# A change to a kernel

A Trainium2 kernel in raw Bass. Each change is traced through the code before it is run; then its result is given, and at the end why.

## The inputs

From the reference program:

~~~python
kernel_name = 'mk_adaln_d2_jaxref_r8_f3e6c4'
~~~

The reference program's inputs, by name, type and shape:

~~~text
L0_attn_x: float32 [1, 2048, 256]
L0_attn_Wq: float32 [256, 256]
L0_attn_Wk: float32 [256, 16]
L0_attn_Wv: float32 [256, 16]
L0_attn_Wo: float32 [256, 256]
L0_attn_bo: float32 [256]
L0_ffn_gate_weight: float32 [8, 256]
L0_ffn_wi: float32 [8, 256, 1024]
L0_ffn_wo: float32 [8, 1024, 256]
L0_c: float32 [1, 256]
L0_wmod: float32 [256, 1536]
L1_attn_W_in: float32 [256, 768]
L1_attn_b_in: float32 [768]
L1_attn_W_out: float32 [256, 256]
L1_attn_b_out: float32 [256]
L1_attn_gamma: float32 [256]
L1_attn_beta: float32 [256]
L1_ffn_gate_w: float32 [8, 256]
L1_ffn_w1: float32 [8, 512, 256]
L1_ffn_w2: float32 [8, 256, 512]
L1_ffn_w3: float32 [8, 512, 256]
L1_c: float32 [1, 256]
L1_wmod: float32 [256, 1536]
~~~

## The kernel

This version passes the check below. Parts that the changes do not touch are left out, as marked.

~~~python
import concourse.bass as bass
from concourse import mybir
from contextlib import ExitStack
FP = mybir.dt.float32
BF = mybir.dt.bfloat16
U32 = mybir.dt.uint32
ALU = mybir.AluOpType
ACT = mybir.ActivationFunctionType
AX = mybir.AxisListType
P = 128
T = 2048
D = 256
NT = T // P
KH = D // P
H, HD = 16, 16
GH = 4
NG = H // GH
QC = 512
NC = T // QC
TQ = QC // P
MODS = 6
SA, CA, GA, SB, CB, GB = range(MODS)
# ... lines 23 to 42 left out
    def step(ins):
        count[0] += 1
        ins.then_inc(sem, 1)
        eng.wait_ge(sem, count[0])
# ... lines 47 to 49 left out
def ln_stats(nc, dve, step, k, q, var_ready):
    tiles = range(TQ * q, TQ * (q + 1))
    for i in tiles:
        last = nc.vector.bn_stats(k.stats[:, i, :], k.x[:, i, :])
    step(last)
    for i in tiles:
        last = nc.vector.bn_aggr(k.mv[:, i, :], k.stats[:, i, :])
    step(last)
    nc.vector.tensor_scalar_add(k.var[:, TQ * q:TQ * (q + 1)], k.mv[:, TQ * q:TQ * (q + 1), 1],
                                EPS).then_inc(var_ready, 1)
def ln_tile_stats(nc, dve, step, k, i, var_ready):
    q = i // TQ
    last = nc.vector.bn_stats(k.stats[:, i, :], k.x[:, i, :])
    if i % TQ == TQ - 1:
# ... lines 64 to 67 left out
        nc.vector.tensor_scalar_add(k.var[:, TQ * q:TQ * (q + 1)], k.mv[:, TQ * q:TQ * (q + 1), 1],
                                    EPS).then_inc(var_ready, 1)
def ln_rstd(nc, pool, k, q, var_ready, rstd_ready):
    pool.wait_ge(var_ready, q + 1)
    s = slice(TQ * q, TQ * (q + 1))
    nc.gpsimd.tensor_tensor(k.rstd[:, s], k.var[:, s], k.mhalf[:, s], ALU.pow).then_inc(rstd_ready, 1)
def ln_apply(nc, dve, step, k, q, scale, shift, rstd_ready, h_ready):
    if rstd_ready is not None:
        dve.wait_ge(rstd_ready, q + 1)
    for i in range(TQ * q, TQ * (q + 1)):
        last = nc.vector.tensor_scalar(k.h[:, i, :], k.x[:, i, :], k.mv[:, i, 0:1], k.rstd[:, i:i + 1],
# ... lines 79 to 82 left out
    nc.vector.tensor_tensor(hq, hq, bcast(shift, TQ), ALU.add).then_inc(h_ready, 1)
def ln_bias(nc, dve, k, q, rstd_ready, bias_ready):
    if rstd_ready is not None:
        dve.wait_ge(rstd_ready, q + 1)
    s = slice(TQ * q, TQ * (q + 1))
    nc.vector.scalar_tensor_tensor(k.nbias[:, s], k.mv[:, s, 0], -1.0, k.rstd[:, s],
                                   ALU.mult, ALU.mult).then_inc(bias_ready, 1)
def ln_normal(nc, act, k, q, bias_ready, norm_ready):
    act.wait_ge(bias_ready, q + 1)
    for i in range(TQ * q, TQ * (q + 1)):
        last = nc.scalar.activation(k.h[:, i, :], k.x[:, i, :], ACT.Identity, bias=k.nbias[:, i:i + 1],
                                    scale=k.rstd[:, i:i + 1])
    last.then_inc(norm_ready, 1)
def ln_modulate(nc, dve, step, k, q, scale, shift, norm_ready, h_ready):
# ... lines 97 to 99 left out
    nc.vector.tensor_tensor(hq, hq, bcast(shift, TQ), ALU.add).then_inc(h_ready, 1)
def transpose_quarter(nc, k, src, q, banks):
    out = []
    for half in range(KH):
        for i in range(TQ):
            last = nc.tensor.transpose(banks[half][:, P * i:P * (i + 1)],
# ... lines 106 to 120 stand in the diff
    chunks, pairs = [], []
    for s, (c, g) in enumerate(groups):
        rows = [(hs, qt) for hs in range(GH) for qt in range(TQ * c, TQ * (c + 1))]
        for n, (hs, qt) in enumerate(rows):
            if c >= PAIRED and n % 2 == 0:
                pairs.append([(s,) + row for row in rows[n:n + 2]])
            for ck in range(c >= PAIRED, c + 1):
                chunks.append((s, hs, qt, ck, (len(pairs) - 1, n % 2) if c >= PAIRED and ck == 1 else None))
    start = [min(u for u, (t, kt) in enumerate(units) if t == s) for s in range(len(groups))]
    upto = [sum(ch[0] <= s for ch in chunks) for s in range(len(groups))]
    NU = len(units)
    due = [(-1, PRE)] + [(start[s] - 1 - MARGIN, upto[s]) for s in range(len(groups)) if upto[s] > PRE]
    due.append((NU - 1, len(chunks)))
    issued = [0] * NU
# ... lines 135 to 137 left out
    for u in range(NU - 2, -1, -1):
        issued[u] = max(issued[u], issued[u + 1] - 5)
    ready = [PRE] + issued
    order = (("A", 0), ("A", 1), ("B", 0), ("A", 2), ("B", 1), ("C", 0), ("A", 3), ("B", 2), ("C", 1), ("B", 3),
             ("C", 2), ("C", 3))
# ... lines 143 to 149 stand in the diff
    pre, n = [], 0
    for c in range(NC):
        for count in EARLY.get(c, ()):
# ... lines 153 to 165 stand in the diff
            first_use.setdefault(ch[4][0], min(u for u in range(NU) if issued[u] > n))
    per_unit, halves, k = [], [], 0
    for u in range(NU + 1):
        mine = [("P", n) for n in range(ready[u], ready[u + 1])] if u < NU else []
        first = len(entries)
        entries += mine + extras[u]
        copies = []
        while k < len(pairs) and first_use[k] <= u + 1:
            copies.append(k)
            k += 1
        if u < NU:
            halves += [("E", u, 0), ("E", u, 1)] + [("K", m) for m in copies]
        per_unit.append((list(range(first, first + len(mine))), list(range(first + len(mine), len(entries))), copies))
    assert k == len(pairs)
    return groups, units, chunks, pairs, halves, start, upto, entries, len(pre), per_unit
def phase_front(nc, k, a, sem, sb):
    groups, units, chunks, pairs, halves, start, upto, entries, NPRE, per_unit = front_schedule()
    at = {e: r for r, e in enumerate(entries)}
    place = {e: h for h, e in enumerate(halves)}
    last_of = {c: max(s for s, (cc, g) in enumerate(groups) if cc == c) for c in range(NC)}
    NU, NS = len(units), len(groups)
    diags = {u: n for n, u in enumerate(u for u, (s, kt) in enumerate(units) if kt >= TQ * groups[s][0])}
    last_unit = {start[s + 1] - 1 if s + 1 < NS else NU - 1: s for s in range(NS)}
    NROWDMA = 8
    ctx = ExitStack()
    with ctx:
        sc = [ctx.enter_context(nc.psum_tensor(f"f_s{s}", [P, 2, QC], FP)) for s in range(2)]
        ring = [ctx.enter_context(nc.psum_tensor(f"f_r{s}", [P, QC], FP)) for s in range(RING)]
        ot = ctx.enter_context(nc.psum_tensor("f_o", [P, QC], FP))
        pj = [sc[1][:, 0, :], sc[1][:, 1, :], ot[:, :]]
        wq, wo = sb("wq", [P, KH, D]), sb("wo", [P, KH, D])
        wqd = sb("wq_by_d", [P, KH, D])
        wk1, wk, wv = sb("wk1", [P, KH, HD]), sb("wk_rep", [P, KH, P]), sb("wv", [P, KH, HD])
        bo, kpart = sb("bo", [P, D]), sb("kpart", [P, 4])
# ... lines 200 to 206 stand in the diff
        ks, vaug = sb("ks", [P, T], BF), sb("vaug", [P, NT, 32])
        qs = sb("qs", [P, NC, H, QC], BF)
        minus = sb("minus", [P, 3, P], BF)
        prob = sb("prob", [P, 2, GH, QC])
# ... lines 211 to 219 stand in the diff
        onT = spare[:, 2 * D:4 * D].rearrange("p (s t n) -> p s t n", s=2, t=KH)
        ZW = E * CAP // P * DW // 2
        zeros = wmod[:, 1, :, :].rearrange("p t n -> p (t n)")[:, 0:ZW]
        marks = sb("marks", [P, 3, E * CAP // P], U32)
# ... lines 224 to 233 left out
        q_in = [sem(f"f_q_in{c}") for c in range(NC)]
        q_rest = sem("f_q_rest")
        ring_done, ring_used = sem("f_ring_done"), [sem(f"f_ring_used{b}") for b in range(RING)]
        gates_ready, wo_ready, bias_added = sem("f_gates_ready"), sem("f_wo_ready"), sem("f_bias_added")
        s_done, e_done, masked = sem("f_s_done"), sem("f_e_done"), sem("f_masked")
        pv_done, o_copied = sem("f_pv_done"), sem("f_o_copied")
        rows_ready, rows_in = sem("f_rows_ready"), [sem(f"f_rows_in{s}") for s in range(NS)]
        zero_set, zeroed, marks_set, marked = sem("f_zero_set"), sem("f_zeroed"), sem("f_marks_set"), sem("f_marked")
        var2_ready, rstd2_ready = sem("f_var2_ready"), sem("f_rstd2_ready")
        block = ctx.enter_context(nc.Block())
        def bank(r):
            return ring[r % RING]
        def uses(r):
            return r // RING + 1
        @block.tensor
        def _(pe):
            def free(r):
                if r >= RING:
                    pe.wait_ge(ring_used[r % RING], uses(r) - 1)
            def turn(c):
# ... lines 254 to 256 left out
                for half in range(KH):
                    for i in range(TQ):
                        last = nc.tensor.transpose(sc[0][:, half, P * i:P * (i + 1)],
                                                   xh[:, c % 2, i, P * half:P * (half + 1)], k.ident[:, :])
# ... lines 261 to 269 left out
            def take_away(c, step, j):
                pe.wait_ge(part_done, 9 * c + 3 * step + j + 1)
                piece = ks[:, QC * c:QC * (c + 1)] if j == 2 else parts[:, c % 2, step, j, :]
                nc.tensor.matmul(pj[j], minus[:, 1 + step if j == 2 else 0, :], piece, start=False, stop=True,
                                 skip_group_check=True).then_inc(pj_done, 1)
            def vals(r, c):
                free(r)
                pe.wait_ge(hT_ready, 2 * c + 2)
                for i in range(TQ):
                    for t in range(KH):
                        last = nc.tensor.matmul(bank(r)[:, HD * i:HD * (i + 1)], hT[:, c % 2, t, P * i:P * (i + 1)],
                                                wv[:, t, :], start=(t == 0), stop=(t == KH - 1))
# ... lines 282 to 292 stand in the diff
                c, g = groups[s]
                pe.wait_ge(part_done, 9 * (c + 1))
                pe.wait_ge(q_in[c], 16 * QLOADS)
                if c == 0 and g:
                    pe.wait_ge(q_rest, 16 * QLOADS)
            def maxima_product(dst, s, hs, qt, ck, w):
                c, g = groups[s]
                for j in range(4):
                    q0 = P * (qt % TQ) + 32 * j
                    last = nc.tensor.matmul(dst[32 * j:32 * (j + 1), :], qs[0:KROWS, c, GH * g + hs, q0:q0 + 32],
                                            ks[0:KROWS, QC * ck:QC * ck + w], start=True, stop=True,
# ... lines 304 to 308 left out
            def first_pass(r, n):
# ... lines 310 to 312 left out
                w = (qt % TQ + 1) * P if diag else QC
                free(r)
                if n == 0 or chunks[n - 1][0] != s:
                    queries(s)
# ... lines 317 to 325 stand in the diff
                ra = at[("A", i)]
                pe.wait_ge(ring_used[ra % RING], uses(ra))
                for t in range(KH):
                    last = nc.tensor.transpose(bank(r)[:, P * t:P * (t + 1)], on[:, i % 2, P * t:P * (t + 1)], k.ident[:, :])
                last.then_inc(ring_done, 1)
            def out_project(r, i):
                free(r)
                rb = at[("B", i)]
                pe.wait_ge(ring_used[rb % RING], uses(rb))
                pe.wait_ge(wo_ready, 2)
                for t in range(KH):
                    last = nc.tensor.matmul(bank(r)[:, 0:D], onT[:, i % 2, t, :], wo[:, t, :],
                                            start=(t == 0), stop=(t == KH - 1))
                last.then_inc(ring_done, 1)
            def entry(r):
                kind, n = entries[r]
                {"V": vals, "M": mod_rows, "P": first_pass, "A": out_turn, "B": norm_turn, "C": out_project}[kind](r, n)
            def scores(u, pair):
# ... lines 344 to 348 left out
                for i in range(2):
                    for j in range(4):
                        k0 = P * kt + 32 * j
                        last = nc.tensor.matmul(sc[h % 2][32 * j:32 * (j + 1), i, off:QC], ks[0:KALL, k0:k0 + 32],
                                                qs[0:KALL, c, GH * g + 2 * pair + i, off:QC],
                                                start=True, stop=True, tile_position=(0, 32 * j))
                last.then_inc(s_done, 1)
            def values(u):
# ... lines 357 to 363 left out
                if kt == 0 and s:
                    pe.wait_ge(o_copied, s)
                for j in range(GH):
                    last = nc.tensor.matmul(ot[32 * j:32 * (j + 1), off:QC], vaug[:, kt, :],
                                            prob[:, u % 2, j, off:QC], start=(kt == 0), stop=(kt == TQ * (c + 1) - 1),
# ... lines 369 to 372 left out
            for m in range(2):
                for half in range(KH):
                    for t in range(KH):
                        last = nc.tensor.matmul(ot[:, 2 * m + half:2 * m + half + 1],
                                                wmod[:, 0, t, D * m + P * half:D * m + P * (half + 1)],
# ... lines 378 to 404 left out
            for r in range(at[("V", NC - 1)] + 1, NPRE):
                entry(r)
            pe.wait_ge(part_done, 9 * NC)
            for u, (s, kt) in enumerate(units):
                mine, more, copies = per_unit[u]
# ... lines 410 to 421 left out
            values(NU - 1)
            for r in per_unit[NU][1]:
                entry(r)
        @block.scalar
        def _(act):
# ... lines 427 to 430 left out
            nc.scalar.activation(silu_c[:, :, :, :].rearrange("p l t n -> p (l t) n"),
                                 last_bcast(c_col[:, :, :].rearrange("p l t -> p (l t)"), P),
                                 ACT.Silu).then_inc(silu_done, 1)
            def copy_turned(c):
                if c >= 2:
                    act.wait_ge(ring_done, at[("V", c - 2)] + 1)
# ... lines 437 to 440 left out
            def piece(c, step, j):
                act.wait_ge(pj_done, 9 * c + 3 * step + j + 1)
                if j == 2:
                    nc.scalar.activation(ks[:, QC * c:QC * (c + 1)], pj[2], ACT.Identity, bias=kpart[:, 3:4],
                                         scale=kpart[:, 0:1]).then_inc(part_done, 1)
                else:
                    if c >= 2:
# ... lines 448 to 457 stand in the diff
                               bank(r)[:, 0:D]).then_inc(ring_used[r % RING], 1)
            def entry(r):
                kind, n = entries[r]
                if kind == "M":
                    copy_mod(r, n)
                if kind == "B":
                    copy_norm(r, n)
            def copy_out(s):
# ... lines 466 to 472 stand in the diff
                               wq[:, t, :].rearrange("p (h d) -> p d h", d=HD)).then_inc(wqd_ready, 1)
            act.wait_ge(col_ready, 2)
            act.wait_ge(const_in, 16 * 2)
            copy_turned(0)
            for c in range(NC):
                for j in range(3):
                    piece(c, 0, j)
                if c + 1 < NC:
                    copy_turned(c + 1)
                for step in range(1, 3):
                    for j in range(3):
                        piece(c, step, j)
            for r in range(NPRE):
                entry(r)
            for u, (s, kt) in enumerate(units):
# ... lines 488 to 491 left out
                for pair in range(2):
                    h = place[("E", u, pair)]
                    act.wait_ge(s_done, h + 1)
                    nc.scalar.activation(prob[:, u % 2, 2 * pair:2 * pair + 2, off:QC], sc[h % 2][:, :, off:QC],
# ... lines 496 to 498 left out
                for r in per_unit[u][0] + per_unit[u][1]:
                    entry(r)
            copy_out(NS - 1)
            for r in per_unit[NU][1]:
                entry(r)
        @block.vector
        def _(dve):
# ... lines 506 to 509 left out
            def normal(c):
# ... lines 511 to 513 left out
                for i in range(TQ):
                    n = TQ * c + i
                    last = nc.vector.tensor_scalar(xh[:, c % 2, i, :], k.x[:, n, :], k.mv[:, n, 0:1], k.rstd[:, n:n + 1],
                                                   ALU.subtract, ALU.mult)
                last.then_inc(xh_ready, 1)
            def copy_v(r, c):
# ... lines 520 to 537 stand in the diff
                t = qt % TQ
                w = (t + 1) * P if ck == c else QC
                dve.wait_ge(ring_done, r + 1)
                if ck == c:
                    nc.vector.tensor_tensor_reduce(unread[:, r % RING, 0:w], bank(r)[:, 0:w], causal[:, QC - w:QC], 1.0, NEG,
                                                   ALU.add, ALU.max, mpart[:, s % 2, hs, t, ck:ck + 1]).then_inc(ring_used[r % RING], 1)
                else:
                    nc.vector.reduce_max(mpart[:, s % 2, hs, t, ck:ck + 1], bank(r)[:, 0:w], AX.X).then_inc(ring_used[r % RING], 1)
                if n + 1 == upto[s]:
                    for m in range(max(0, r - RING + 1), r + 1):
                        dve.wait_ge(ring_used[m % RING], uses(m))
# ... lines 549 to 553 left out
            def normalise(r, i):
                dve.wait_ge(ring_done, r + 1)
                heads = bank(r)[:, :].rearrange("p (h d) -> p h d", d=32)
                step(nc.vector.reciprocal(inv[:, i % 2, :], heads[:, :, HD]))
                nc.vector.tensor_tensor(on[:, i % 2, :].rearrange("p (h d) -> p h d", d=HD), heads[:, :, 0:HD],
                                        last_bcast(inv[:, i % 2, :], HD), ALU.mult).then_inc(ring_used[r % RING], 1)
            def add_out(r, i):
                dve.wait_ge(ring_done, r + 1)
                dve.wait_ge(bias_added, i // TQ + 1)
                nc.vector.tensor_tensor(k.x[:, i, :], k.x[:, i, :], bank(r)[:, 0:D], ALU.add).then_inc(ring_used[r % RING], 1)
                dve.wait_ge(ring_used[r % RING], uses(r))
                ln_tile_stats(nc, dve, step, k, i, var2_ready)
            def entry(r):
                kind, n = entries[r]
# ... lines 568 to 571 left out
                if kind == "A":
                    normalise(r, n)
                if kind == "C":
# ... lines 575 to 582 left out
            nc.vector.tensor_copy(modcol[:, 0, :], ot[:, 0:KH]).then_inc(col_ready, 1)
            nc.vector.tensor_scalar_add(modcol[:, 1, :], ot[:, KH:2 * KH], 1.0).then_inc(col_ready, 1)
            normal(1)
            stats(2)
            stats(3)
            normal(2)
            normal(3)
            dve.wait_ge(causal_set, 2)
# ... lines 591 to 598 stand in the diff
                entry(r)
            dve.wait_ge(rstd2_ready, NC)
        @block.sync
        def _(sp):
            for layer, col in enumerate((a.L0_c, a.L1_c)):
                sp.dma_start(c_col[:, layer, :], col.rearrange("a (t p) -> p (a t)", p=P),
                             allow_slow_non_contiguous=True).then_inc(c_in, 16)
            wm = [w.rearrange("(t p) n -> p t n", p=P) for w in (a.L0_wmod, a.L1_wmod)]
            sp.dma_start(wmod[:, 0, :, 0:512], wm[0][:, :, 0:512]).then_inc(wmod_in[0], 16)
# ... lines 608 to 612 left out
            sp.dma_start(wmod[:, 0, :, 512:MODS * D], wm[0][:, :, 512:MODS * D]).then_inc(wmod_in[1], 16)
            sp.dma_start(wmod[:, 1, :, :], wm[1]).then_inc(wmod_in[2], 16)
# ... lines 615 to 619 left out
            def load_queries(c, h0, h1, landed):
                for part in range(3):
                    sp.wait_ge(spilled[part], 16 * (c + 1))
                src = k.q_dram[c, :, :, :].rearrange("s (d h) n -> (s d) (h n)", d=HD)[:, QC * h0:QC * h1]
                dst = qs[:, c, :, :].rearrange("r h n -> r (h n)")[:, QC * h0:QC * h1]
                for row, count in ((0, 3 * HD), (3 * HD, 3 * HD), (6 * HD, HD)):
                    sp.dma_start(dst[row:row + count, :], src[0:count, :]).then_inc(landed, 16)
# ... lines 627 to 632 left out
                            .rearrange("o h (t b r) -> o (h t) b r", b=4, r=32)[:, :, b, :]
                        sp.dma_start(dst, m2t[32 * b + NT * part:32 * b + NT * (part + 1), s, :]).then_inc(rows_in[s], 16)
            spill(0)
            load_queries(0, 0, GH, q_in[0])
# ... lines 637 to 653 stand in the diff
                    with nc.allow_non_contiguous_dma(reason="7680 numbers, off the critical path"):
                        for n in range(3):
                            sp.dma_start(side[:, :, n, 0], marks[:, n, :].bitcast(FP)).then_inc(marked, 16)
            sp.wait_ge(marked, 16 * 3)
        @block.gpsimd
        def _(pool):
            step = stepper(pool, pool_step, [0])
            nc.gpsimd.memset(k.mhalf[:, :], -0.5).then_inc(half_set, 1)
            step(nc.gpsimd.memset(k.ident[:, :], 0.0))
            nc.gpsimd.affine_select(out=k.ident[:, :], in_=k.ident[:, :], compare_op=ALU.not_equal, fill=1.0,
                                    base=0, pattern=[[-1, P]], channel_multiplier=1).then_inc(ident_set, 1)
            pool.wait_ge(half_set, 1)
            ln_rstd(nc, pool, k, 0, var1_ready, rstd1_ready)
            pool.wait_ge(ident_set, 1)
            pool.wait_ge(const_in, 16 * 2)
            nc.gpsimd.tensor_scalar(minus[:, 0, :], k.ident[:, :], -1.0, None, ALU.mult).then_inc(minus_set, 1)
            for n in range(1, 3):
                nc.gpsimd.tensor_scalar(minus[:, n, :], k.ident[:, :], kpart[:, n:n + 1], None, ALU.mult).then_inc(minus_set, 1)
            for c in range(1, NC):
                ln_rstd(nc, pool, k, c, var1_ready, rstd1_ready)
# ... lines 674 to 676 left out
            nc.gpsimd.memset(causal[:, :], 0.0).then_inc(causal_set, 1)
            pool.wait_ge(causal_set, 1)
            nc.gpsimd.affine_select(out=causal[:, QC - P:QC], in_=causal[:, QC - P:QC], compare_op=ALU.is_ge, fill=NEG,
                                    base=0, pattern=[[-1, P]], channel_multiplier=1).then_inc(causal_set, 1)
# ... lines 681 to 693 stand in the diff
                pool.wait_ge(xh_ready, NC)
                for t in range(KH):
                    nc.gpsimd.tensor_tensor(wo[:, t, :], wo[:, t, :], k.mod[:, 0, GA, :], ALU.mult).then_inc(wo_ready, 1)
                nc.gpsimd.tensor_tensor(bo[:, :], bo[:, :], k.mod[:, 0, GA, :], ALU.mult).then_inc(done, 1)
# ... lines 698 to 718 stand in the diff
                        pool.wait_ge(e_done, place[("E", u, pair)] + 1)
# ... lines 720 to 727 stand in the diff
    sp.dma_start(k.wo_e[:, s, :, :], a.L0_ffn_wo[e, :, :].rearrange("(t p) n -> p t n", p=P)).then_inc(k.w_in0[s], 16)
MIX_LOADS = 8
def load_mix(sp, k, a):
# ... lines 731 to 740 left out
def phase_router(nc, k, a, sem, layer, gate_w):
    ctx = ExitStack()
    L = f"r{layer}_"
    with ctx:
        def sb(name, shape, dt=FP):
            return ctx.enter_context(nc.sbuf_tensor(L + name, shape, dt))
        rows = Named()
        rows.x, rows.mv, rows.rstd, rows.nbias, rows.h = k.x, k.mv, k.rstd, k.nbias, k.h
        if layer == 0:
# ... lines 750 to 754 left out
        tp = [[ctx.enter_context(nc.psum_tensor(f"{L}tp{s}{t}", [P, QC], FP)) for t in range(KH)] for s in range(2)]
# ... lines 756 to 759 left out
        hT = sb("hT", [P, 2, KH, QC]) if layer == 0 else k.hT1[:, :].rearrange("p (s t n) -> p s t n", s=2, t=KH)
        plT = ctx.enter_context(nc.psum_tensor(L + "plT", [P, QC], FP))
        lT = sb("lT", [P, 2, QC])
# ... lines 763 to 927 left out
        def _(act):
# ... lines 929 to 936 left out
            def copy_logit(q):
# ... lines 938 to 940 left out
                nc.scalar.copy(lT[0:E, q % 2, :], plT[0:E, :]).then_inc(lT_ready, 1)
            for q in range(NC):
                if q >= 2:
                    act.wait_ge(lT_done, q - 1)
                for half in range(KH):
                    act.wait_ge(tp_done, 2 * q + half + 1)
                    nc.scalar.copy(hT[:, q % 2, half, :], tp[q % 2][half][:, :]).then_inc(hT_ready, 1)
# ... lines 948 to 964 left out
        def _(dve):
# ... lines 966 to 975 left out
            dve.wait_ge(iota_ready, 3 if layer == 0 else 6)
# ... lines 977 to 1009 left out
            if layer == 0:
                step(ts(tmp[1][:, :, :], rank[:, :, :], float(CAP), None, ALU.is_lt))
                step(tt(tmp[1][:, :, :], tmp[1][:, :, :], one_hot[0][:, :, :], ALU.mult))
                kept = small[0]
# ... lines 1014 to 1023 left out
            else:
# ... lines 1025 to 1045 left out
                dve.sem_inc(inv_ready, 1)
# ... lines 1047 to 1120 left out
def phase_experts0(nc, k, a, sem):
# ... lines 1122 to 1124 left out
    with ctx:
# ... lines 1126 to 1143 left out
        o_copied = sem("p5_o_copied")
# ... lines 1145 to 1170 left out
        def _(pe):
# ... lines 1172 to 1181 left out
            def expert(i, s, more):
# ... lines 1183 to 1194 left out
                for r, (r0, rn) in enumerate(RT):
                    b = (3 * s + r) % 2
                    pe.wait_ge(o_copied, e * 3 + r + 1)
# ... lines 1198 to 1215 left out
        def _(act):
            act.sem_inc(gelu_done, 2)
            with act.Fori(0, E // 2) as i:
                for s in range(2):
# ... lines 1220 to 1222 left out
                    nc.scalar.copy(rowsT[:, s, 1, :], pt[1][:, :]).then_inc(rowsT_ready, 1)
# ... lines 1224 to 1227 left out
        def _(dve):
            dve.sem_inc(o_copied, 2)
            def pair(i, first):
                for s in range(2):
# ... lines 1232 to 1234 left out
                    for r, (r0, rn) in enumerate(RT):
                        dve.wait_ge(o_done, e * 3 + r + 1)
                        if rn == P:
                            nc.vector.scalar_tensor_tensor(outr[:, s, r, :], po[(3 * s + r) % 2][:, :],
                                                           rows[:, s, r, D + 1:D + 2], k.mod[:, 0, GB, :],
                                                           ALU.mult, ALU.mult).then_inc(o_copied, 1)
                        else:
                            nc.vector.scalar_tensor_tensor(outr[:, s, r, 0:P], po[(3 * s + r) % 2][:, 0:P],
                                                           side[:, s, 1:2], gb2[:, :],
                                                           ALU.mult, ALU.mult).then_inc(o_copied, 1)
            for t in range(KH):
                rn = RT[2][1]
                nc.vector.tensor_copy(gb2[rn * t:rn * (t + 1), :],
                                      k.mod[rn * t:rn * (t + 1), 0, GB, P * t:P * (t + 1)]).then_inc(gb_ready, 1)
# ... lines 1249 to 1253 left out
        def _(pool):
            for e in range(E):
                s = e % 2
                for r, (r0, rn) in enumerate(RT):
                    pool.wait_ge(o_copied, e * 3 + r + 1 + 2)
                    if rn == P:
                        nc.gpsimd.indirect_dma_start(
                            out=k.sum0, out_offset=bass.IndirectOffsetOnAxis(ap=rows[:, s, r, D:D + 1].bitcast(U32), axis=0),
                            in_=outr[:, s, r, :], in_offset=None, compute_op=ALU.add).then_inc(stored[s], 16)
                    else:
                        nc.gpsimd.indirect_dma_start(
                            out=halves, out_offset=bass.IndirectOffsetOnAxis(ap=side[:, s, 0:1].bitcast(U32), axis=0),
                            in_=outr[:, s, r, 0:P], in_offset=None, compute_op=ALU.add).then_inc(stored[s], 16)
            for s in range(2):
                pool.wait_ge(stored[s], 16 * STORES * (E // 2))
def phase_mix(nc, k, a, sem):
    ctx = ExitStack()
    with ctx:
        def sb(name, shape, dt=FP):
            return ctx.enter_context(nc.sbuf_tensor("m_" + name, shape, dt))
        def ps(name, shape):
            return ctx.enter_context(nc.psum_tensor("m_" + name, shape, FP))
# ... lines 1276 to 1299 left out
        A = sb("A", [P, KH])
# ... lines 1301 to 1303 left out
        rstd2 = sb("rstd2", [P, NT])
# ... lines 1305 to 1307 left out
        inner.var, inner.rstd, inner.mhalf, inner.nbias = var2, rstd2, k.mhalf, nbias2
        x_in = [sem(f"m_x_in{q}") for q in range(NC)]
        var_ready, rstd_ready = sem("m_var_ready"), sem("m_rstd_ready")
        var2_ready, rstd2_ready = sem("m_var2_ready"), sem("m_rstd2_ready")
# ... lines 1312 to 1335 left out
        def _(pool):
# ... lines 1337 to 1349 left out
            def token_weights(q):
                pool.wait_ge(norm_ready, 2 * TQ * (q + 1))
                s = slice(TQ * q, TQ * (q + 1))
                nc.gpsimd.tensor_tensor(inv_n[:, s, :].rearrange("p i s -> p (i s)"),
                                        norm2[:, s, :].rearrange("p i s -> p (i s)"),
                                        k.mhalf[:, 0:2 * TQ], ALU.pow).then_inc(inv_ready, 1)
                pool.wait_ge(inv_ready, q + 1)
                nc.gpsimd.tensor_tensor(w_tok[:, s, 0], inv_n[:, s, 0], inv_n[:, s, 1], ALU.mult).then_inc(w_ready, 1)
            def add_gated(q):
# ... lines 1359 to 1362 left out
                nc.gpsimd.tensor_tensor(quarter(k.x, q), quarter(k.x, q), quarter(k.h, q), ALU.add).then_inc(hb_ready, 1)
# ... lines 1364 to 1385 left out
        def _(dve):
# ... lines 1387 to 1420 left out
            gate = k.mod[:, 1, GA, :]
# ... lines 1422 to 1445 left out
            for i in range(TQ, NT):
                products(i)
                if i == 2 * TQ - 1:
                    tt(w_out[:, :, :], w_out[:, :, :], bcast(gate, KH), ALU.mult).then_inc(wout_ready, 1)
                    tt(b_out[:, :], b_out[:, :], gate, ALU.mult).then_inc(wout_ready, 1)
# ... lines 1451 to 1464 left out
            nc.vector.tensor_scalar(A[:, :], pAt[:, :], 0.25, 0.5, ALU.mult, ALU.add).then_inc(A_ready, 1)
            dve.wait_ge(A_ready, 1)
            dve.wait_ge(wout_ready, 3)
            nc.vector.tensor_scalar(w_sc[:, 0, :], w_out[:, 0, :], A[:, 0:1], None, ALU.mult).then_inc(wsc_ready, 1)
# ... lines 1469 to 1471 left out
            tt(b_all[:, :], pbc, b_out[:, :], ALU.add).then_inc(wc_ready, 1)
            dve.wait_ge(wc_ready, 2)
            for i in range(NT):
                if i % TQ == 0:
                    q = i // TQ
                    dve.wait_ge(hb_ready, q + 1)
                    tt(quarter(k.x, q), quarter(k.x, q), bcast(b_all[:, :], TQ), ALU.add).then_inc(sum_ready, 1)
                    dve.wait_ge(sum_ready, q + 1)
                dve.wait_ge(y_done, i + 1)
                tt(k.x[:, i, :], k.x[:, i, :], pk[i % 2][:, :], ALU.add).then_inc(y_used, 1)
# ... lines 1482 to 1488 left out
        def _(act):
# ... lines 1490 to 1511 left out
            nc.scalar.copy(wqT[:, :, :].rearrange("p t n -> p (t n)"), pwc[:, :]).then_inc(wqT_ready, 1)
# ... lines 1513 to 1530 left out
            nc.scalar.activation(w_sc[:, 1, :], w_out[:, 1, :], ACT.Copy, scale=A[:, 1:2]).then_inc(wsc_ready, 1)
# ... lines 1532 to 1601 left out
def phase_experts1(nc, k, a, sem, out):
    FT = F1 // P
    ctx = ExitStack()
    with ctx:
# ... lines 1606 to 1608 left out
        py = [ctx.enter_context(nc.psum_tensor(f"e1_y{s}", [P, D], FP)) for s in range(2)]
# ... lines 1610 to 1697 left out
        def _(act):
            def rows(i, s):
                b = 2 * i + s
                act.wait_ge(t_done, b + 1)
                nc.scalar.copy(xT[:, s, :, :], px[:, :, :]).then_inc(xT_ready, 1)
# ... lines 1703 to 1708 left out
            def gate_weights(i, s):
                e = act.value_load(k.block_expert[0:1, bass.ds(2 * i + s, 1)], min_val=0, max_val=E - 1)
                nc.scalar.copy(wg[:, s, :], k.w1T[:, e, 0, :]).then_inc(wg_ready, 1)
# ... lines 1712 to 1729 left out
        def _(dve):
            def gate(b):
# ... lines 1732 to 1752 left out
            nc.vector.tensor_tensor(w_part[:, :], w_part[:, :], pw[:, 1, :], ALU.add).then_inc(w_step, 1)
            dve.wait_ge(w_step, 2)
            nc.vector.tensor_tensor(w_row[:, :], w_part[:, :], pw[:, 0, :], ALU.add).then_inc(w_step, 1)
# ... lines 1756 to 1774 left out
        def _(pool):
# ... lines 1776 to 1781 left out
            def scatter(b, s):
# ... lines 1783 to 1785 left out
                nc.gpsimd.indirect_dma_start(
                    out=k.sum1, out_offset=bass.IndirectOffsetOnAxis(ap=k.row_of[:, b:b + 1], axis=0),
                    in_=y[:, s, :], in_offset=None, compute_op=ALU.add).then_inc(stored[s], 16)
# ... lines 1789 to 1823 left out
def build(nc, a, out, upto=99):
    ctx = ExitStack()
    with ctx:
        def sem(name):
            return ctx.enter_context(nc.semaphore(name))
        early = []
        def early_sem(name):
            early.append(nc.alloc_semaphore(name=name))
            return early[-1]
        def sbuf(stack, name, shape, dt=FP):
            return stack.enter_context(nc.sbuf_tensor("k_" + name, shape, dt))
# ... lines 1835 to 1846 left out
        k.mod = sbuf(ctx, "mod", [P, 2, MODS, D])
        k.mv = sbuf(ctx, "mv", [P, NT, 2])
        k.var = sbuf(ctx, "var", [P, NT])
        k.rstd = sbuf(ctx, "rstd", [P, NT])
        k.mhalf = sbuf(ctx, "mhalf", [P, NT])
        k.weight = sbuf(ctx, "weight", [P, 2, NT])
        k.block_expert = sbuf(ctx, "block_expert", [P, NB], U32)
        k.ident = sbuf(ctx, "ident", [P, P])
        k.ident_bf = sbuf(ctx, "ident_bf", [P, P], BF)
        k.maskq = sbuf(ctx, "maskq", [P, P], BF)
        k.before = sbuf(ctx, "before", [P, P], BF)
# ... lines 1858 to 1932 left out
~~~

## The check

Each version is built for the chip and then run in the instruction-level simulator with its race detector on. The run must end, and the outputs must be finite and agree with the reference within bounds. A version can fail by a data race, a semaphore race, a deadlock, NaN or inf, wrong values, a read of memory that it has not written, or a refusal by the build. The simulator fills memory that was never written with NaN and refuses most reads of bytes that still belong to an earlier tile.

## Change 1, to the kernel above

~~~diff
--- before.py
+++ after.py
@@ -106,15 +106,16 @@
                                        src[:, TQ * q + i, P * half:P * (half + 1)], k.ident[:, :])
         out.append(last)
     return out
-PRE = 44
-EARLY = {2: (2, 2, 2, 1, 1, 1, 1, 1, 1), 3: (3, 3, 3, 2, 2, 2, 2, 2, 2)}
+PRE = 45
+EARLY = {2: (2,) * 9, 3: (3,) * 9}
 MARGIN = 4
+GATE_AT = 8
+MOD_ORDER = [GA, SA, CA, SB, CB, GB] + list(range(MODS, 2 * MODS))
 RING = 3
 QLOADS = 3
 COPIES = 3
 PAIRED = NC
-ORDER = ([(c, 0) for c in range(NC)] + [(NC - 1, g) for g in range(1, NG)]
-         + [(c, g) for c in range(NC - 2, -1, -1) for g in range(1, NG)])
+ORDER = [(c, g) for c in range(NC) for g in range(NG)]
 def front_schedule():
     groups = list(ORDER)
     units = [(s, kt) for s, (c, g) in enumerate(groups) for kt in range(TQ * (c + 1))]
@@ -143,7 +144,7 @@
     extras = {u: [] for u in range(NU + 1)}
     for s, (c, g) in enumerate(groups):
         if (c, g) == [t for t in groups if t[0] == c][-1]:
-            first = min(start[s] + TQ * (c + 1) + 2, NU - len(order) + 1) if c else NU
+            first = (start[4] + 2, start[8] + 2, start[15] - 4, NU)[c]
             for n, (kind, t) in enumerate(order):
                 extras[min(first + n, NU)].append((kind, TQ * c + t))
     entries = []
@@ -153,13 +154,10 @@
             pre += [("P", n + j) for j in range(count)]
             n += count
         pre.append(("V", c))
-    for m in range(PRE - n):
-        pre.append(("P", n + m))
-        if m % 2 == 0 and m // 2 < 6:
-            pre.append(("M", m // 2))
-    assert ("M", 5) in pre
-    for e in pre:
-        entries.append(e)
+    assert n == PRE
+    entries += pre
+    for n, m in enumerate(MOD_ORDER):
+        extras[1 + n].append(("M", m))
     first_use = {}
     for n, ch in enumerate(chunks):
         if ch[4]:
@@ -200,7 +198,7 @@
         c_col, silu_c = sb("c_col", [P, 2, KH]), sb("silu_c", [P, 2, KH, P])
         wmod = sb("wmod", [P, 2, KH, MODS * D])
         modcol = sb("modcol", [P, 2, KH])
-        gate_mag, gate_sgn = sb("gate_mag", [P, 2, D]), sb("gate_sgn", [P, 2, D])
+        gate_mag, gate_sgn = sb("gate_mag", [P, D]), sb("gate_sgn", [P, D])
         xh = k.h[:, 0:2 * TQ, :].rearrange("p (s i) d -> p s i d", s=2)
         hT = k.h[:, 2 * TQ:4 * TQ, :].rearrange("p i d -> p (i d)").rearrange("p (s t n) -> p s t n", s=2, t=KH)
         parts = sb("q_parts", [P, 2, 3, KH, QC], BF)
@@ -211,9 +209,7 @@
         mpart = sb("mpart", [P, 2, GH, TQ, NC])
         mneg, m2, m2t = sb("mneg", [P, GH, TQ]), sb("m2", [P, 2, GH, TQ], BF), sb("m2t", [P, NS, 32], BF)
         causal, unread = sb("causal", [P, QC]), sb("unread", [P, RING, QC], BF)
-        kept = k.h[:, :, :].rearrange("p i d -> p (i d)").rearrange("p (s g n) -> p s g n", s=2, g=NG)
-        own = sb("oT", [P, 2, NG, QC])
-        oT = [own[:, 0], own[:, 1], kept[:, 0], kept[:, 1]]
+        oT = sb("oT", [P, 2, NG, QC])
         spare = wmod[:, 0, :, :].rearrange("p t n -> p (t n)")
         inv = sb("inv_sum", [P, 2, H])
         on = spare[:, 0:2 * D].rearrange("p (s d) -> p s d", s=2)
@@ -282,11 +278,10 @@
                 last.then_inc(ring_done, 1)
             def mod_rows(r, n):
                 free(r)
-                layer, piece = divmod(n, 3)
+                layer, m = divmod(n, MODS)
                 pe.wait_ge(wmod_in[1 + layer], 16)
                 for t in range(KH):
-                    last = nc.tensor.matmul(bank(r)[:, :], silu_c[:, layer, t, :],
-                                            wmod[:, layer, t, 512 * piece:512 * (piece + 1)],
+                    last = nc.tensor.matmul(bank(r)[:, 0:D], silu_c[:, layer, t, :], wmod[:, layer, t, D * m:D * (m + 1)],
                                             start=(t == 0), stop=(t == KH - 1))
                 last.then_inc(ring_done, 1)
             def queries(s):
@@ -317,9 +312,9 @@
                 maxima_product(bank(r)[:, 0:w], s, hs, qt, ck, w).then_inc(ring_done, 1)
             def out_turn(r, i):
                 free(r)
-                pe.wait_ge(o_copied, last_of[i // TQ] + 1)
+                pe.wait_ge(o_copied, NG * (i // TQ) + NG)
                 for g in range(NG):
-                    last = nc.tensor.transpose(bank(r)[:, P * g:P * (g + 1)], oT[i // TQ][:, g, P * (i % TQ):P * (i % TQ + 1)], k.ident[:, :])
+                    last = nc.tensor.transpose(bank(r)[:, P * g:P * (g + 1)], oT[:, i // TQ % 2, g, P * (i % TQ):P * (i % TQ + 1)], k.ident[:, :])
                 last.then_inc(ring_done, 1)
             def norm_turn(r, i):
                 free(r)
@@ -448,10 +443,9 @@
                         act.wait_ge(spilled[step], 16 * (c - 1))
                     nc.scalar.copy(parts[:, c % 2, step, j, :], pj[j]).then_inc(part_done, 1)
             def copy_mod(r, n):
-                layer, third = divmod(n, 3)
+                layer, m = divmod(n, MODS)
                 act.wait_ge(ring_done, r + 1)
-                nc.scalar.copy(k.mod[:, layer, :, :].rearrange("p m d -> p (m d)")[:, 512 * third:512 * (third + 1)],
-                               bank(r)[:, :]).then_inc(ring_used[r % RING], 1)
+                nc.scalar.copy(k.mod[:, layer, m, :], bank(r)[:, 0:D]).then_inc(ring_used[r % RING], 1)
             def copy_norm(r, i):
                 act.wait_ge(ring_done, r + 1)
                 nc.scalar.copy(onT[:, i % 2, :, :].rearrange("p t n -> p (t n)"),
@@ -466,7 +460,9 @@
                 c, g = groups[s]
                 u = max(v for v in last_unit if last_unit[v] == s)
                 act.wait_ge(pv_done, u + 1)
-                nc.scalar.copy(oT[c][:, g, :], ot[:, :]).then_inc(o_copied, 1)
+                if c >= 2 and g == 0:
+                    act.wait_ge(ring_done, at[("A", TQ * (c - 2) + TQ - 1)] + 1)
+                nc.scalar.copy(oT[:, c % 2, g, :], ot[:, :]).then_inc(o_copied, 1)
             act.wait_ge(wq_in, 16 * 3)
             for t in range(KH):
                 nc.scalar.copy(wqd[:, t, :].rearrange("p (d h) -> p d h", d=HD),
@@ -520,18 +516,19 @@
                 dve.wait_ge(ring_done, r + 1)
                 nc.vector.tensor_copy(vaug[:, TQ * c:TQ * (c + 1), 0:HD],
                                       bank(r)[:, 0:TQ * HD].rearrange("p (i d) -> p i d", d=HD)).then_inc(ring_used[r % RING], 1)
-            def gates(layer):
-                for n in range(3):
-                    r = at[("M", 3 * layer + n)]
-                    dve.wait_ge(ring_used[r % RING], uses(r))
-                m = k.mod[:, layer, :, :].rearrange("p (b m) d -> p b m d", b=2)
-                step(nc.vector.tensor_scalar_add(m[:, :, 1, :], m[:, :, 1, :], 1.0))
-                gate = m[:, :, 2, :]
-                step(nc.vector.tensor_scalar(gate_sgn[:, :, :], gate, 0.0, 2.0, ALU.is_ge, ALU.mult))
-                step(nc.vector.scalar_tensor_tensor(gate_mag[:, :, :], gate, -1.0, gate, ALU.mult, ALU.max))
-                step(nc.vector.tensor_scalar_max(gate_mag[:, :, :], gate_mag[:, :, :], 0.25))
-                step(nc.vector.scalar_tensor_tensor(gate, gate_sgn[:, :, :], -1.0, gate_mag[:, :, :], ALU.add, ALU.mult))
-                dve.sem_inc(gates_ready, 1)
+            def have(layer, m):
+                r = at[("M", MODS * layer + m)]
+                dve.wait_ge(ring_used[r % RING], uses(r))
+            def gate_row(layer, m):
+                have(layer, m)
+                gate = k.mod[:, layer, m, :]
+                step(nc.vector.tensor_scalar(gate_sgn[:, :], gate, 0.0, 2.0, ALU.is_ge, ALU.mult))
+                step(nc.vector.scalar_tensor_tensor(gate_mag[:, :], gate, -1.0, gate, ALU.mult, ALU.max))
+                step(nc.vector.tensor_scalar_max(gate_mag[:, :], gate_mag[:, :], 0.25))
+                step(nc.vector.scalar_tensor_tensor(gate, gate_sgn[:, :], -1.0, gate_mag[:, :], ALU.add, ALU.mult))
+            def scale_row(layer, m):
+                have(layer, m)
+                step(nc.vector.tensor_scalar_add(k.mod[:, layer, m, :], k.mod[:, layer, m, :], 1.0))
             def maxima(r, n):
                 s, hs, qt, ck, mate = chunks[n]
                 c, g = groups[s]
@@ -591,8 +588,17 @@
             for r in range(NPRE):
                 entry(r)
             for u in range(NU):
-                if u in (2, 4):
-                    gates(u // 2 - 1)
+                if u == GATE_AT:
+                    gate_row(0, GA)
+                    dve.sem_inc(gates_ready, 1)
+                if u == NU - 6:
+                    scale_row(0, CB)
+                    gate_row(0, GB)
+                if u == NU - 4:
+                    for m in (CA, CB):
+                        scale_row(1, m)
+                    for m in (GA, GB):
+                        gate_row(1, m)
                 for r in per_unit[u][0] + per_unit[u][1]:
                     entry(r)
             for r in per_unit[NU][1]:
@@ -637,17 +643,17 @@
             load_queries(0, GH, H, q_rest)
             for c in range(1, NC):
                 spill(c)
+                load_queries(c, 0, H, q_in[c])
                 if c >= 2:
                     rows(c - 2)
-                load_queries(c, 0, H, q_in[c])
             for s in range(2, NS):
                 rows(s)
-                if s == 2:
+                if s == 8:
                     sp.wait_ge(zero_set, 1)
                     flat = k.disp[0:E * CAP, :].rearrange("(p r) d -> p (r d)", p=P)
                     for half in range(2):
                         sp.dma_start(flat[:, ZW * half:ZW * (half + 1)], zeros[:, :]).then_inc(zeroed, 16)
-                if s == 6:
+                if s == 12:
                     sp.wait_ge(zeroed, 16 * 2)
                     sp.wait_ge(marks_set, 3)
                     side = k.disp[0:E * CAP, D:DW].rearrange("(p r) (n two) -> p r n two", p=P, two=2)
@@ -681,13 +687,14 @@
             pool.wait_ge(pool_step, 3)
             nc.gpsimd.affine_select(out=k.before[:, :], in_=k.ones_bf[:, :], compare_op=ALU.is_gt, fill=0.0,
                                     base=0, pattern=[[1, P]], channel_multiplier=-1)
-            pool.wait_ge(ring_done, at[("M", 5)] + 1)
-            nc.gpsimd.memset(zeros[:, :], 0.0).then_inc(zero_set, 1)
             per = E * CAP // P
             for n, (base, each) in enumerate(((T, 1), (2 * T, 2), (2 * T + 1, 2))):
                 nc.gpsimd.iota(marks[:, n, :], pattern=[[each, per]], base=base,
                                channel_multiplier=each * per).then_inc(marks_set, 1)
             done = sem("f_bias_step")
+            def clear():
+                pool.wait_ge(ring_done, at[("M", MOD_ORDER[-1])] + 1)
+                nc.gpsimd.memset(zeros[:, :], 0.0).then_inc(zero_set, 1)
             def fold_gate():
                 pool.wait_ge(gates_ready, 1)
                 pool.wait_ge(wo_in, 16)
@@ -698,21 +705,18 @@
                 pool.wait_ge(done, 1)
             def add_bias(c):
                 nc.gpsimd.tensor_tensor(quarter(k.x, c), quarter(k.x, c), bcast(bo[:, :], TQ), ALU.add).then_inc(bias_added, 1)
-            done_order = sorted(range(NC), key=lambda c: at[("C", TQ * c + TQ - 1)])
-            unit_of = {r: v for v in range(NU) for r in per_unit[v][1]}
-            rstd_after = {unit_of[at[("C", TQ * c + TQ - 1)]] + 1: n for n, c in enumerate(done_order) if at[("C", TQ * c + TQ - 1)] in unit_of}
-            def rstd2(n):
-                c = done_order[n]
-                pool.wait_ge(var2_ready, n + 1)
-                s_ = slice(TQ * c, TQ * (c + 1))
-                nc.gpsimd.tensor_tensor(k.rstd[:, s_], k.var[:, s_], k.mhalf[:, s_], ALU.pow).then_inc(rstd2_ready, 1)
+            rstd_after = {u: n for n, u in enumerate([max(v for v in range(NU) if ("C", TQ * c + TQ - 1) in
+                                                          [entries[r] for r in per_unit[v][1]]) + 1 for c in range(NC - 1)])
+                          for u in [u]}
             for u, (s, kt) in enumerate(units):
-                if u == 12:
+                if u == 16:
                     fold_gate()
-                if u in range(13, 17):
-                    add_bias(u - 13)
+                if u in (17, 18, 19, 24):
+                    add_bias((17, 18, 19, 24).index(u))
+                if u == 26:
+                    clear()
                 if u in rstd_after:
-                    rstd2(rstd_after[u])
+                    ln_rstd(nc, pool, k, rstd_after[u], var2_ready, rstd2_ready)
                 if u in diags:
                     off = (kt - TQ * groups[s][0]) * P
                     for pair in range(2):
@@ -720,8 +724,7 @@
                         block_ = prob[:, u % 2, 2 * pair:2 * pair + 2, off:off + P]
                         nc.gpsimd.affine_select(out=block_, in_=block_, compare_op=ALU.is_ge, fill=0.0, base=0,
                                                 pattern=[[0, 2], [1, P]], channel_multiplier=-1).then_inc(masked, 1)
-            for n in range(len(rstd_after), NC):
-                rstd2(n)
+            ln_rstd(nc, pool, k, NC - 1, var2_ready, rstd2_ready)
             pool.wait_ge(rstd2_ready, NC)
 def load_weights0(sp, k, a, e, s):
     sp.dma_start(k.wi[:, s, :, :], a.L0_ffn_wi[e, :, :].rearrange("(t p) n -> p t n", p=P)).then_inc(k.w_in0[s], 16)
~~~

### Trace

1. Hunks in order.
 - Constants: PRE 45, EARLY 9×2 and 9×3, GATE_AT, MOD_ORDER; ORDER becomes c-major.
 - `extras`: new `first` units for A/B/C entries.
 - `pre`: M entries leave it and go to `extras[1 + n]`, twelve of them.
 - SBUF: `gate_mag`/`gate_sgn` halve; `oT` becomes one two-slot tensor, and the `k.h` alias `kept` goes.
 - PE: `mod_rows` makes 256 columns; `out_turn` has a new `o_copied` count and slot.
 - ACT: `copy_mod` per row; `copy_out` writes slot c%2 with a `ring_done` wait.
 - DVE: `gates` split into `gate_row`/`scale_row` at u=8, NU-6, NU-4.
 - SP: `rows(c-2)` after `load_queries(c)`; zero and mark DMAs at s=8 and 12.
 - Pool: `clear()` at u=26, new units for `fold_gate`, `add_bias`, `ln_rstd`.

2. Schedule numbers. There are 16 groups, s = 4c+g. Units per group are 4, 8, 12, 16, so c=0 covers 0..15, c=1 16..47, c=2 48..95, c=3 96..159; NU=160. `start[4]`=16, `start[8]`=48, `start[15]`=144. `first` is therefore 18, 50, 140, 160. The A/B/C runs occupy 18..29, 50..61, 140..151, and all twelve at 160.

3. Chunks. PAIRED=NC=4, so no chunk is paired and `pairs` is empty; `assert k == len(pairs)` holds. Each c=0 group has 16 chunks, so `upto` starts 16, 32, 48, 64, then 96, 128. EARLY sums to 18+27=45, so `assert n == PRE` holds. The due points are 48 by unit 3, 64 by unit 7, 96 by unit 11; the steady rate is 4 per unit against the step of 5 in `issued[u + 1] - 5`. Back from 96 at unit 11 this gives 46 at unit 1, which is feasible. The lines that fill between due points are left out.

4. Do the early chunks read queries not yet loaded? For c=2 chunks 0..17 go out; chunk 16 opens group 1, which is (0,1). `queries(1)` waits `part_done` 9, `q_in[0]` 48 and, by `if c == 0 and g`, `q_rest` 48. SP issues `load_queries(0, GH, H, q_rest)` before `spill(1)`, and its three DMAs reach 48. For c=3 chunks 18..44 are groups 1 and 2, under the same `q_rest`. The read is covered.

5. Does moving `rows(c - 2)` on SP make a cycle? SP runs spill(2), load(2), rows(0), spill(3), load(3), rows(1). rows(0) needs chunk 15, sent by PE in the eighth count of c=2. ACT's `piece(3, ...)` needs `spilled[step]` at 32, from spill(1), already issued. rows(1) needs chunk 31, issued inside c=3. PE needs nothing from load(2) or load(3) for those. No cycle appears.

6. Pre entries end with V3, so `range(at[("V", NC - 1)] + 1, NPRE)` is empty on PE, and ACT/DVE walk the same `NPRE`. M entries are at units 1..12: GA in 1, the last (M 11) in 12. ACT's `entry` handles M from `per_unit[u][1]`; DVE ignores it as before.

7. `mod_rows`: layer 1 is n=6..11 through `divmod(n, MODS)`, the wait is `wmod_in[1 + layer]`. Columns 0:512 of layer 0 come under `wmod_in[0]`; the m=0,1 rows read them, as do the `ot` modcol products earlier on PE; that wait is in left-out lines. Output is 256 fp32, half a bank; `start=(t == 0)` begins its own group, and `free(r)` keeps the earlier user out.

8. Does `on`/`onT` overwrite `wmod[:, 0]` before layer 0 rows are read? Those M entries are at units 1..6. `normalise` waits `ring_done` of A at unit 18 or later. The Trainium skill's TensorE page has matmuls complete in program order, so all M reads precede it. `zeros` lies in `wmod[:, 1]`; `clear` waits `at[("M", MOD_ORDER[-1])] + 1`, and element 11 is the last M issued.

9. DVE gates. At u=8 `have(0, GA)` waits for the ring use ACT gave in unit 1; ACT and PE need only DVE entries of units ≤1 for it, so no cycle. Each of the four instructions goes through `step`, which waits its own completion. `gates_ready` is then 1, and Pool's `fold_gate` at u=16 reads the row. The old code also added 1 to layer 0 CA. Is that row read later? The front uses `modcol[:, 1, :]` with its own +1.0; the printed later readers use GB of layer 0 and layer 1 rows. Layer 0 CB, GB and layer 1 CA, CB, GA, GB are all still transformed. Other readers are left out.

10. `oT`. copy_out for c=2 g=0 (ends unit 59) waits A3, sent at unit 24; c=3 g=0 (ends 111) waits A7, at unit 56. Both are far earlier in PE's order, so the wait neither hangs nor leaves the slot unprotected. Later g follow on ACT's FIFO after that wait. `out_turn` waits `NG * (i // TQ) + NG`: 4, 8, 12, 16, which matches copies in s order. Slot 0 for c=2 is read at 140..151 and nobody overwrites it; slot 1 takes c=3.

11. Unit 18 waits for `copy_out(3)`. Group 3 ends at unit 15; the offset (end + 2 units past the next start) equals the former `start[s] + TQ * (c + 1) + 2`. The placing of `copy_out` inside ACT's loop is left out, but this lead is unchanged.

12. Pool. u=16..19 are not diagonal (group 4's are 20..23), so `fold_gate` and `add_bias(0..2)` run after e_done of unit 15, and `add_bias(3)` at 24. `out_project(C0)` is at 18+5=23 and waits `wo_ready` 2; C0's `add_out` waits `bias_added` 1. Both precede Pool's mask for unit 20 and need no later PE work. `add_bias` on `k.x` follows `xh_ready` NC, and `add_out` waits `i // TQ + 1`, in the same c order.

13. `rstd_after`: C3 at 29, C7 at 61, C11 at 151 give {30:0, 62:1, 152:2}. At u=30 Pool waits `var2_ready` before masking unit 30. Does C3 in unit 29 need that mask? PE's `values(NU - 1)` after the loop indicates values trail by one, so iteration 29 needs mask 28. B3 (unit 27) and its ACT copy also precede. Units 62 and 152 are not diagonal (68.. and 156..). C quarters finish in order 0..3, so `ln_rstd`'s `q + 1` and slice agree. The last quarter runs after the loop, at `NC - 1`.

14. SP at s=8 waits `zero_set`, set at Pool u=26; group 8's rows are due at unit 43. Pool does not wait on SP's later rows before 26, and PE needs only rows of earlier groups until then. At s=12 the marks follow `zeroed` 32 and `marks_set` 3, as the DMA page requires a completion wait for dependent transfers.

15. Weighing: no fault was found. The riskiest new access is the reuse of `oT[:, c % 2]` by `copy_out`, closed by `act.wait_ge(ring_done, at[("A", TQ * (c - 2) + TQ - 1)] + 1)`. The remaining doubt lies in left-out PE and ACT loop lines, whose ordering against the new units is not visible. The forecast is a pass.

Verdict before the run: it passes the check (chance of passing: 80 in 100).

### Result

The version passed the check. It also gave the right result on a Trainium2 chip.

## Why change 1 passed

A near version deadlocked:

~~~text
DeadlockException: Deadlock detected!
simulate(): machine quiescent with 29 timeline(s) still parked — deadlock:
  core 0 I-10313: parked on SemWait { wait: SyncWait { sync_type: semaphore, id: 166, ant_name: Some("f_zero_set"), wait_mode: sem_ge_imm, wait_value: Some(1), wait_reg: None }, receive_overhead_ns: 0 }
  core 0 I-1050: parked on SemWait { wait: SyncWait { sync_type: semaphore, id: 153, ant_name: Some("f_rows_in3"), wait_mode: sem_ge_imm, wait_value: Some(128), wait_reg: None }, receive_overhead_ns: 12 }
[cut]
~~~

From that version to this one:

~~~diff
--- before.py
+++ after.py
@@ -649,10 +649,10 @@
             for s in range(2, NS):
                 rows(s)
-                if s == 2:
+                if s == 8:
                     sp.wait_ge(zero_set, 1)
                     flat = k.disp[0:E * CAP, :].rearrange("(p r) d -> p (r d)", p=P)
                     for half in range(2):
                         sp.dma_start(flat[:, ZW * half:ZW * (half + 1)], zeros[:, :]).then_inc(zeroed, 16)
-                if s == 6:
+                if s == 12:
                     sp.wait_ge(zeroed, 16 * 2)
                     sp.wait_ge(marks_set, 3)
~~~

The riskiest place is SP's `sp.wait_ge(zero_set, 1)`, which stalls every later `rows(s)` on that queue. The change moves the only increment of `zero_set` from before Pool's unit loop into `clear()`, run at `if u == 26:`.

The near version waited at `if s == 2:`, ahead of `rows(3)`. Group 3 starts at unit 12. Its products need `rows_in[3]` at 128, which is 8 row DMAs of 16. Pool cannot reach unit 26, because it waits on `e_done` for the diagonal units 12 to 15 and 20 to 23. So SP waits for Pool, Pool for later units, and PE for SP. The message shows both ends: I-10313 parked on `f_zero_set` at 1 and I-1050 on `f_rows_in3` at 128; these are likely SP and PE.

`if s == 8:` keeps it right. The stall then precedes only `rows(9)` and what follows it on SP, and group 9 starts at unit 60. Pool's last mask before unit 26 is unit 23, in group 4, whose rows SP has already sent. `clear()` also needs the last M row, issued in unit 12. The wait at `if s == 12:` needs only SP's own zero DMAs and `marks_set`, raised before the loop.

The rule, from the code: a blocking wait on an in-order queue must not precede work its signaller needs to reach its increment. In the old kernel the `memset` stood before Pool's loop.

The trace in hindsight. The forecast was right. Step 14 decided it: it put `zero_set` at Pool u=26 and stated that PE needs only earlier groups' rows until then, which is exactly the relation the near version breaks. It did not name `rows(9)` and unit 60 as the first work held back, though its bound is sufficient.

Step 11 is false in one point. The removed line ends in `if c else NU`, so the old kernel put the A, B and C entries of c=0 at NU and not two units after their last group. The lead of two units was the old one for c=2 and c=3, and for c=0 it is new. The other steps hold.

Step 3's chunk filling, step 7's `wmod_in[0]` wait, step 11's placing of `copy_out` and step 13's reading that values trail by one unit all rested partly on left-out lines. The pass settles these for the simulated run, including the schedule's asserts and the order of `copy_out` against the A entries.

To carry over. When a signal moves later into a unit loop, list everything its waiter's queue issues after the wait, and check that the signaller can reach its increment without any of it.
